# A change to a kernel

A Trainium2 kernel in raw Bass. Each change is traced through the code before it is run; then its result is given, and at the end why.

## The kernel

This version passes the check below.

~~~python
from contextlib import ExitStack
import concourse.bass as bass
from concourse import mybir
P = 128
F32 = mybir.dt.float32
F32R = mybir.dt.float32r
I32 = mybir.dt.int32
ONE_HOT = (4, 13, 18, 19, 20, 21, 22, 23)
ROWS_PER_CHUNK = 125
DIRECT = 6
def feature_order(feats):
    return [f for f in range(feats) if f not in ONE_HOT] + list(ONE_HOT)
def input_order(feats, dense):
    order = feature_order(feats)
    rows = []
    for some in (range(DIRECT, feats), range(1, DIRECT)):
        for n in some:
            for m in range(n):
                a, b = sorted((order[m], order[n]))
                rows.append(b * (b - 1) // 2 + a)
    return rows + list(range(len(rows), len(rows) + dense))
ALU = mybir.AluOpType
ACT = mybir.ActivationFunctionType
def dlrm_tower(nc, dense, ids, idsT, tables, w1, b1, w2, b2, w3, y):
    B, FEATS = ids.shape
    D = tables[0].shape[1]
    DENSE = dense.shape[1]
    H1, H2 = w2.shape
    FLAT = w1.shape[0]
    PAIRS = FEATS * (FEATS - 1) // 2
    assert D == P and FLAT == PAIRS + DENSE
    TILE = P
    TT = 4
    BLOCK = TILE * TT
    BLOCKS = B // BLOCK
    ROWS = 32
    J = P // ROWS
    G = BLOCK // J
    GT = TILE // J
    N = FEATS - DIRECT
    XP = DIRECT * (DIRECT - 1) // 2
    MAIN = PAIRS - XP
    X_AT = P - ROWS
    PER_BANK = 4
    GATHERED = [f for f in range(FEATS) if f not in ONE_HOT]
    GF = len(GATHERED)
    QUADS = -(-GF // PER_BANK)
    HALF = BLOCK // 2
    HT = HALF // TILE
    O = len(ONE_HOT)
    R = ROWS_PER_CHUNK
    CHUNKS = [tables[f].shape[0] // R for f in ONE_HOT]
    MAXC = max(CHUNKS)
    GROUP = 2
    GROUPS = [c // GROUP for c in CHUNKS]
    GROUP_AT = [sum(GROUPS[:o]) for o in range(O + 1)]
    GH = GROUP_AT[O]
    SLOTS = 6
    ID_SLOTS = O // 2
    STEPS = O + HT * QUADS
    STAGES = 4
    assert all(tables[f].shape[0] == R * c and c % GROUP == 0 for f, c in zip(ONE_HOT, CHUNKS))
    assert 2 * GH % SLOTS == 0
    UNIT = PER_BANK
    UNITS = GT // UNIT
    GRAM_BANKS = 3
    ZB = -(-N // PER_BANK)
    KC = -(-MAIN // P)
    MAIN_ROWS = [min(P, MAIN - k * P) for k in range(KC)]
    K_ROWS = MAIN_ROWS[:-1] + [X_AT + XP + DENSE]
    assert MAIN_ROWS[-1] <= X_AT and XP + DENSE <= ROWS and MAIN_ROWS[-1] >= X_AT - ROWS
    C1 = H1 // P
    C2 = H2 // P
    def quad(q):
        return range(q * PER_BANK, min(GF, (q + 1) * PER_BANK))
    X_QUADS = -(-DIRECT // PER_BANK)
    X_PAIRS = [(m, n) for n in range(1, DIRECT) for m in range(n)]
    PRODUCTS = 3
    assert XP % PRODUCTS == 0 and C2 <= KC - 1
    EMBT_BANKS = 3
    def tile_plan(t):
        mine = range(O * t // HT, O * (t + 1) // HT)
        plan = []
        for i, o in enumerate(mine):
            share = range(QUADS * i // len(mine), QUADS * (i + 1) // len(mine))
            plan += [("quad", t, q) for q in share] + [("one_hot", o)]
        return plan
    plans = [tile_plan(t) for t in range(HT)]
    last_plans = [[step for step in plan if step[0] == "quad"] for plan in plans]
    PREPARED = 3
    assert sum(map(len, plans)) == STEPS and STEPS % EMBT_BANKS == 0 and O > PREPARED
    ctx = ExitStack()
    with ctx:
        def sb(name, shape, dt=F32):
            return ctx.enter_context(nc.sbuf_tensor(name, shape, dt))
        def ps(name, shape):
            return ctx.enter_context(nc.psum_tensor(name, shape, F32))
        def sem(name):
            return ctx.enter_context(nc.semaphore(name))
        idx = sb("idx", [P, TT, FEATS], I32)
        extra = sb("extra", [P, TT, XP + DENSE])
        products = sb("products", [P, PRODUCTS, D])
        emb = sb("emb", [P, 2, GF, D])
        tbl_parts = sb("tbl_parts", [R, 2, sum(CHUNKS), D], F32R)
        ids_rows = sb("ids_rows", [R, ID_SLOTS, HALF], I32)
        one_hot = sb("one_hot", [R, SLOTS, GROUP, HALF], F32R)
        row_i = sb("row_i", [R, 1], I32)
        minus_row = sb("minus_row", [R, 1])
        embT = sb("embT", [P, TT, TILE, ROWS])
        gram = sb("gram", [P, N, G])
        flatT = sb("flatT", [P, KC, BLOCK])
        h1T = sb("h1T", [P, C1, BLOCK])
        y_sb = sb("y_sb", [1, BLOCK])
        w1_sb = sb("w1_sb", [P, KC, H1])
        w2_sb = sb("w2_sb", [P, C1, H2])
        w3_sb = sb("w3_sb", [P, C2])
        b1_sb = sb("b1_sb", [P, C1])
        b2_sb = sb("b2_sb", [P, C2])
        ident = sb("ident", [P, P])
        flat = h1T[:, :, :].rearrange("p c n -> p (c n)")[:, 0:J * MAIN].rearrange("p (j k) -> p j k", j=J)
        h2T = flatT
        embT_feats = embT[:, :, :, :].rearrange("p t c f -> p t f c")
        gram_flat = gram[0:R, :, :].rearrange("p n g -> p (n g)")
        stage = [gram_flat[:, 0:MAXC * D], gram_flat[:, MAXC * D:2 * MAXC * D],
                 h1T[0:R, :, :].rearrange("p c n -> p (c n)")[:, 0:MAXC * D],
                 flatT[0:R, :, :].rearrange("p c n -> p (c n)")[:, 0:MAXC * D]]
        part_at = [sum(CHUNKS[:o]) for o in range(O)]
        embT_ps = [ps(f"embT_ps{i}", [P, 512]) for i in range(EMBT_BANKS)]
        gram_ps = [ps(f"gram_ps{i}", [P, 512]) for i in range(GRAM_BANKS)]
        late_ps = [ps(f"late_ps{i}", [P, 512]) for i in range(2)]
        ident_zeroed = sem("ident_zeroed")
        ident_ready = sem("ident_ready")
        pad_zeroed = sem("pad_zeroed")
        weights_loaded = sem("weights_loaded")
        idx_loaded = [sem(f"idx_loaded{t}") for t in range(TT)]
        gathered = [[sem(f"gathered{b}_{q}") for q in range(QUADS)] for b in range(2)]
        gather_allowed = sem("gather_allowed")
        turned = sem("turned")
        row_dotted = sem("row_dotted")
        w1_gap_zeroed = sem("w1_gap_zeroed")
        flatT_gap_zeroed = sem("flatT_gap_zeroed")
        extra_turned = sem("extra_turned")
        extra_ready = sem("extra_ready")
        rows_numbered = sem("rows_numbered")
        minus_row_ready = sem("minus_row_ready")
        ids_relative = sem("ids_relative")
        staged = [sem(f"staged{i}") for i in range(STAGES)]
        high_ready = sem("high_ready")
        low_ready = sem("low_ready")
        ids_loaded = [sem(f"ids_loaded{i}") for i in range(ID_SLOTS)]
        one_hot_built = sem("one_hot_built")
        one_hot_used = sem("one_hot_used")
        embT_ready = sem("embT_ready")
        dotted = sem("dotted")
        gram_ready = sem("gram_ready")
        z_turned = sem("z_turned")
        flat_ready = sem("flat_ready")
        dense_loaded = sem("dense_loaded")
        flat_turned = sem("flat_turned")
        flatT_ready = sem("flatT_ready")
        h1_summed = sem("h1_summed")
        h1_ready = sem("h1_ready")
        h2_summed = sem("h2_summed")
        h2_ready = sem("h2_ready")
        y_summed = sem("y_summed")
        y_ready = sem("y_ready")
        y_stored = sem("y_stored")
        block = ctx.enter_context(nc.Block())
        def each_block(eng, body):
            body(0)
            with eng.Fori(1, BLOCKS - 1) as s:
                body(s)
            body(BLOCKS - 1)
        def last(s):
            return isinstance(s, int) and s == BLOCKS - 1
        def alone(s, half):
            return last(s) and half == 1
        def steps(s, half, t):
            mine = last_plans if alone(s, half) else plans
            before = sum(len(plan) for plan in mine[:t])
            for at, step in enumerate(mine[t], before):
                yield step[0], step[1:], (O + at) % EMBT_BANKS, O + STEPS * (2 * s + half) + at
        def copied(s, half, t):
            return [before for kind, _, _, before in steps(s, half, t) if kind == "quad"][-1] + 1
        def z_after(o):
            return range(min(ZB, max(0, 2 * o - 1)), min(ZB, 2 * o + 1))
        def following(s, half):
            return (s, 1) if half == 0 else (s + 1, 0)
        def first(s):
            return isinstance(s, int) and s == 0
        @block.sync
        def _(sp):
            def load_idx(s, t):
                if not first(s):
                    sp.wait_ge(turned, QUADS * (TT * (s - 1) + t + 1))
                sp.dma_start(idx[:, t, :], ids[bass.ds(s * BLOCK + t * TILE, TILE), :]).then_inc(idx_loaded[t], 16)
            def load_ids(s, half, some):
                for o in some:
                    f = ONE_HOT[o]
                    if not (first(s) and half == 0 and o < ID_SLOTS):
                        sp.wait_ge(one_hot_built, GH * (2 * s + half - (o < ID_SLOTS)) +
                                   GROUP_AT[(o - ID_SLOTS) % O + 1])
                    src = idsT[f:f + 1, bass.ds(s * BLOCK + half * HALF, HALF)].to_broadcast([R, HALF])
                    sp.dma_start(ids_rows[:, o % ID_SLOTS, :], src).then_inc(ids_loaded[o % ID_SLOTS], 16)
            def load_dense(s):
                if not first(s):
                    sp.wait_ge(extra_turned, s)
                src = dense[bass.ds(s * BLOCK, BLOCK), :].rearrange("(t p) f -> p t f", t=TT)
                sp.dma_start(extra[:, :, XP:XP + DENSE], src).then_inc(dense_loaded, 16)
            load_idx(0, 0)
            load_ids(0, 0, range(ID_SLOTS))
            for t in range(1, TT):
                load_idx(0, t)
            load_ids(0, 0, range(ID_SLOTS, O))
            sp.wait_ge(w1_gap_zeroed, 1)
            for k in range(KC):
                sp.dma_start(w1_sb[0:MAIN_ROWS[k], k, :], w1[k * P:k * P + MAIN_ROWS[k], :]).then_inc(weights_loaded, 16)
            sp.dma_start(w1_sb[X_AT:X_AT + XP + DENSE, KC - 1, :], w1[MAIN:FLAT, :]).then_inc(weights_loaded, 16)
            sp.dma_start(w2_sb[:, :, :], w2.rearrange("(k p) n -> p k n", p=P)).then_inc(weights_loaded, 16)
            sp.dma_start(w3_sb[:, :], w3).then_inc(weights_loaded, 16)
            sp.dma_start(b1_sb[:, :], b1).then_inc(weights_loaded, 16)
            sp.dma_start(b2_sb[:, :], b2).then_inc(weights_loaded, 16)
            load_dense(0)
            load_ids(0, 1, range(O))
            with sp.Fori(1, BLOCKS) as s:
                for half in range(2):
                    load_ids(s, half, range(PREPARED))
                    for t in range(half * HT, (half + 1) * HT):
                        load_idx(s, t)
                    if half == 1:
                        load_dense(s)
                    load_ids(s, half, range(PREPARED, O))
        @block.gpsimd
        def _(pool):
            pool.memset(ident[:, :], 0.0).then_inc(ident_zeroed, 1)
            pool.wait_ge(ident_zeroed, 1)
            pool.affine_select(out=ident[:, :], in_=ident[:, :], compare_op=ALU.not_equal, fill=1.0, base=0,
                               pattern=[[-1, P]], channel_multiplier=1).then_inc(ident_ready, 1)
            pool.iota(row_i[:, :], pattern=[[0, 1]], base=0, channel_multiplier=-1).then_inc(rows_numbered, 1)
            def gathers(s):
                for t in range(TT):
                    pool.wait_ge(idx_loaded[t], 16 * (s + 1))
                    for q in range(QUADS):
                        if not (first(s) and t < 2):
                            pool.wait_ge(turned, QUADS * (TT * s + t - 2) + q + 1)
                            if q < X_QUADS:
                                pool.wait_ge(row_dotted, XP * (TT * s + t - 1))
                        pool.sem_inc(gather_allowed, 1)
                        for f in quad(q):
                            pool.indirect_dma_start(
                                emb[:, t % 2, f, :], None, tables[GATHERED[f]][:, :],
                                bass.IndirectOffsetOnAxis(ap=idx[:, t, GATHERED[f]:GATHERED[f] + 1], axis=0),
                            ).then_inc(gathered[t % 2][q], 16)
            each_block(pool, gathers)
        @block.tensor
        def _(pe):
            pe.wait_ge(ident_ready, 1)
            pe.wait_ge(pad_zeroed, TT)
            def bank_free(before):
                if not (isinstance(before, int) and before < EMBT_BANKS):
                    pe.wait_ge(embT_ready, before - EMBT_BANKS + 1)
            def read_one_hot(s, half, o, bank, before):
                bank_free(before)
                if first(s) and half == 0:
                    pe.wait_ge(low_ready, o + 1)
                for i in range(GROUPS[o]):
                    k = GROUP_AT[o] + i
                    pe.wait_ge(one_hot_built, GH * (2 * s + half) + k + 1)
                    for c in range(GROUP):
                        chunk = i * GROUP + c
                        for part in range(2):
                            mm = pe.matmul(embT_ps[bank][:, 0:HALF], tbl_parts[:, part, part_at[o] + chunk, :],
                                           one_hot[:, (half * GH + k) % SLOTS, c, :],
                                           start=(chunk == 0 and part == 0),
                                           stop=(chunk == CHUNKS[o] - 1 and part == 1))
                    mm.then_inc(one_hot_used, 1)
            def turn(s, t, q, bank, before):
                pe.wait_ge(gathered[t % 2][q], 16 * len(quad(q)) * (2 * s + t // 2 + 1))
                bank_free(before)
                for i in range(len(quad(q))):
                    mm = pe.transpose(embT_ps[bank][:, i * P:(i + 1) * P], emb[:, t % 2, q * PER_BANK + i, :],
                                      ident[:, :])
                mm.then_inc(turned, 1)
            def dots(s, t):
                for u in range(UNITS):
                    same = u - GRAM_BANKS if u >= GRAM_BANKS else (UNITS - 1 - u) // GRAM_BANKS * GRAM_BANKS + u - UNITS
                    if not (first(s) and t == 0 and same < 0):
                        pe.wait_ge(gram_ready, UNITS * (TT * s + t) + same + 1)
                    for i in range(UNIT):
                        c = (u * UNIT + i) * J
                        o = gram_ps[u % GRAM_BANKS][:, i * J * N:(i + 1) * J * N]
                        mm = pe.matmul(o, embT[:, t, c:c + J, :], embT[:, t, c:c + J, DIRECT:FEATS],
                                         start=True, stop=True)
                    mm.then_inc(dotted, 1)
            def turn_extra(s):
                pe.wait_ge(row_dotted, XP * TT * (s + 1))
                pe.wait_ge(dense_loaded, 16 * (s + 1))
                if not first(s):
                    pe.wait_ge(*(h2_ready, C2 * s) if last(s) else (h1_ready, C1 * s))
                for t in range(TT):
                    mm = pe.transpose(late_ps[1][0:XP + DENSE, t * P:(t + 1) * P], extra[:, t, :], ident[:, :])
                mm.then_inc(extra_turned, 1)
            def turn_dots(s, z):
                if z == 0:
                    pe.wait_ge(gram_ready, UNITS * TT * (s + 1))
                    pe.wait_ge(extra_ready, s + 1)
                    if not first(s):
                        pe.wait_ge(y_ready, s)
                elif z >= 2:
                    pe.wait_ge(flat_ready, ZB * s + z - 1)
                for i, n in enumerate(range(z * PER_BANK, min(N, (z + 1) * PER_BANK))):
                    mm = pe.transpose(late_ps[(1 + z) % 2][:, i * P:(i + 1) * P], gram[:, n, :], ident[:, :])
                mm.then_inc(z_turned, 1)
            def turn_flat(s):
                pe.wait_ge(flat_ready, ZB * (s + 1))
                for k in range(KC):
                    if k >= 2:
                        pe.wait_ge(flatT_ready, KC * s + k - 1)
                    for j in range(J):
                        mm = pe.transpose(late_ps[(1 + ZB + k) % 2][0:MAIN_ROWS[k], j * P:(j + 1) * P],
                                          flat[:, j, k * P:k * P + MAIN_ROWS[k]], ident[:, :])
                    mm.then_inc(flat_turned, 1)
            def layer1(s):
                pe.wait_ge(flatT_ready, KC * (s + 1))
                pe.wait_ge(extra_ready, s + 1)
                pe.wait_ge(flatT_gap_zeroed, 1)
                for c in range(C1):
                    if c >= 2:
                        pe.wait_ge(h1_ready, C1 * s + c - 1)
                    for k in range(KC):
                        rows = K_ROWS[k]
                        mm = pe.matmul(late_ps[(1 + ZB + KC + c) % 2][:, :], w1_sb[0:rows, k, c * P:(c + 1) * P],
                                       flatT[0:rows, k, :], start=(k == 0), stop=(k == KC - 1))
                    mm.then_inc(h1_summed, 1)
            def layer2(s, after_extra):
                pe.wait_ge(h1_ready, C1 * (s + 1))
                for c in range(C2):
                    if c == 1 and after_extra:
                        pe.wait_ge(extra_ready, s + 2)
                    for k in range(C1):
                        mm = pe.matmul(late_ps[(1 + ZB + KC + C1 + c) % 2][:, :], w2_sb[:, k, c * P:(c + 1) * P],
                                         h1T[:, k, :], start=(k == 0), stop=(k == C1 - 1))
                    mm.then_inc(h2_summed, 1)
            def layer3(s):
                pe.wait_ge(h2_ready, C2 * (s + 1))
                for k in range(C2):
                    mm = pe.matmul(late_ps[(1 + ZB + KC + C1 + C2) % 2][0:1, :], w3_sb[:, k:k + 1], h2T[:, k, :],
                                     start=(k == 0), stop=(k == C2 - 1))
                mm.then_inc(y_summed, 1)
            def tile(s, half, t):
                for kind, what, bank, before in steps(s, half, t):
                    if kind == "quad":
                        turn(s, half * HT + what[0], what[1], bank, before)
                        continue
                    o = what[0]
                    read_one_hot(*following(s, half), o, bank, before)
                    if half == 0 and not first(s):
                        for z in z_after(o):
                            turn_dots(s - 1, z)
                        if o == O - 2:
                            turn_flat(s - 1)
                if half == 0 and t == 1 and not first(s):
                    layer1(s - 1)
                if half == 1 and t == 1:
                    turn_extra(s)
                    if not first(s) and not last(s):
                        layer2(s - 1, True)
                pe.wait_ge(embT_ready, copied(s, half, t))
                dots(s, half * HT + t)
                if alone(s, half) and t == 0:
                    layer2(s - 1, False)
            def body(s):
                for half in range(2):
                    for t in range(HT):
                        tile(s, half, t)
                if first(s):
                    pe.wait_ge(weights_loaded, 16 * (KC + 5))
                else:
                    layer3(s - 1)
            for o in range(O):
                read_one_hot(0, 0, o, o % EMBT_BANKS, o)
            each_block(pe, body)
            for z in range(ZB):
                turn_dots(BLOCKS - 1, z)
            turn_flat(BLOCKS - 1)
            layer1(BLOCKS - 1)
            layer2(BLOCKS - 1, False)
            layer3(BLOCKS - 1)
        @block.vector
        def _(dve):
            dve.memset(w1_sb[X_AT - ROWS:X_AT, KC - 1, :], 0.0).then_inc(w1_gap_zeroed, 1)
            for t in range(TT):
                dve.memset(embT[:, t, :, FEATS:ROWS], 0.0).then_inc(pad_zeroed, 1)
            def split_low(o):
                at = slice(part_at[o], part_at[o] + CHUNKS[o])
                raw = stage[o % STAGES][:, 0:CHUNKS[o] * D].rearrange("p (c d) -> p c d", d=D)
                dve.wait_ge(high_ready, o + 1)
                dve.tensor_tensor(tbl_parts[:, 1, at, :], raw, tbl_parts[:, 0, at, :].bitcast(F32),
                                  ALU.subtract).then_inc(low_ready, 1)
            def build(s, half, o):
                dve.wait_ge(ids_relative, O * (2 * s + half) + o + 1)
                for i in range(GROUPS[o]):
                    k = GROUP_AT[o] + i
                    if not (first(s) and half == 0 and k < SLOTS):
                        dve.wait_ge(one_hot_used, GH * (2 * s + half) + k - SLOTS + 1)
                    for c in range(GROUP):
                        chunk = i * GROUP + c
                        done = dve.tensor_scalar(one_hot[:, (half * GH + k) % SLOTS, c, :],
                                                 ids_rows[:, o % ID_SLOTS, :].bitcast(F32),
                                                 float(R * chunk), None, ALU.is_equal)
                    done.then_inc(one_hot_built, 1)
            def copy_dots(s, z):
                if z == 0 and not first(s):
                    dve.wait_ge(h2_summed, C2 * s)
                dve.wait_ge(z_turned, ZB * s + z + 1)
                for i, n in enumerate(range(DIRECT + z * PER_BANK, DIRECT + min(N, (z + 1) * PER_BANK))):
                    at = n * (n - 1) // 2 - XP
                    done = dve.tensor_copy(
                        flat[:, :, at:at + n],
                        late_ps[(1 + z) % 2][:, i * P:(i + 1) * P].rearrange("p (j m) -> p j m", j=J)[:, :, 0:n])
                done.then_inc(flat_ready, 1)
            def dot_rows(s, t):
                for q in range(X_QUADS):
                    dve.wait_ge(gathered[t % 2][q], 16 * len(quad(q)) * (2 * s + t // 2 + 1))
                if t == 0 and not first(s):
                    dve.wait_ge(extra_turned, s)
                for i, (m, n) in enumerate(X_PAIRS):
                    if not (first(s) and t == 0 and i < PRODUCTS):
                        dve.wait_ge(row_dotted, XP * (TT * s + t) + i - PRODUCTS + 1)
                    dve.tensor_tensor_reduce(
                        out=products[:, i % PRODUCTS, :], in0=emb[:, t % 2, m, :], in1=emb[:, t % 2, n, :],
                        scale=1.0, scalar=0.0, op0=ALU.mult, op1=ALU.add,
                        accum_out=extra[:, t, i:i + 1]).then_inc(row_dotted, 1)
            def tile(s, half, t):
                for kind, what, _, _ in steps(s, half, t):
                    if kind == "one_hot":
                        o = what[0]
                        build(*following(s, half), o)
                        if half == 0 and not first(s) and o >= 1:
                            for z in z_after(o - 1):
                                copy_dots(s - 1, z)
                    if kind == "quad" and what[1] == X_QUADS - 1:
                        dot_rows(s, half * HT + t)
            def body(s):
                for half in range(2):
                    for t in range(HT):
                        tile(s, half, t)
            for o in range(O):
                if o == 0:
                    build(0, 0, o)
                split_low(o)
                if o > 0:
                    build(0, 0, o)
            dve.memset(flatT[X_AT - ROWS:X_AT, KC - 1, :], 0.0).then_inc(flatT_gap_zeroed, 1)
            each_block(dve, body)
            for z in range(ZB):
                copy_dots(BLOCKS - 1, z)
        @block.scalar
        def _(act):
            SPLIT_AHEAD = 2
            def load_table(o):
                f = ONE_HOT[o]
                act.dma_start(stage[o % STAGES][:, 0:CHUNKS[o] * D].rearrange("p (c d) -> p c d", d=D),
                              tables[f].rearrange("(c p) d -> p c d", p=R)).then_inc(staged[o % STAGES], 16)
            def split_high(o):
                raw = stage[o % STAGES][:, 0:CHUNKS[o] * D].rearrange("p (c d) -> p c d", d=D)
                act.wait_ge(staged[o % STAGES], 16 * (o // STAGES + 1))
                act.copy(tbl_parts[:, 0, part_at[o]:part_at[o] + CHUNKS[o], :], raw).then_inc(high_ready, 1)
            def prepare(s, half, o):
                act.wait_ge(ids_loaded[o % ID_SLOTS], 16 * (2 * (2 * s + half) + o // ID_SLOTS + 1))
                ids_of = ids_rows[:, o % ID_SLOTS, :]
                act.activation(ids_of.bitcast(F32), ids_of, ACT.Identity, bias=minus_row[:, :]).then_inc(ids_relative, 1)
            def prepare_after(s, half, o):
                if o + PREPARED < O:
                    prepare(s, half, o + PREPARED)
                elif not alone(s, half):
                    prepare(*following(s, half), o + PREPARED - O)
            def copy_one_hot(s, half, o, bank):
                act.wait_ge(one_hot_used, GH * (2 * s + half) + GROUP_AT[o + 1])
                act.copy(embT_feats[:, half * HT:(half + 1) * HT, GF + o, :],
                         embT_ps[bank][:, 0:HALF].rearrange("p (t c) -> p t c", t=HT)).then_inc(embT_ready, 1)
            def copy_turned(s, t, q, bank):
                n = len(quad(q))
                act.wait_ge(turned, QUADS * (TT * s + t) + q + 1)
                act.copy(embT_feats[:, t, quad(q)[0]:quad(q)[0] + n, :],
                         embT_ps[bank][:, 0:n * P].rearrange("p (f c) -> p f c", f=n)).then_inc(embT_ready, 1)
            def copy_gram(s, t):
                if t == 0 and not first(s):
                    act.wait_ge(z_turned, ZB * s)
                for u in range(UNITS):
                    act.wait_ge(dotted, UNITS * (TT * s + t) + u + 1)
                    g = t * GT + u * UNIT
                    for j in range(J):
                        rows = slice(j * ROWS, (j + 1) * ROWS)
                        src = gram_ps[u % GRAM_BANKS][rows, 0:UNIT * J * N].rearrange(
                            "p (g j n) -> p g j n", g=UNIT, j=J)[:, :, j, :]
                        dst = gram[rows, :, g:g + UNIT].rearrange("p n g -> p g n")
                        done = act.copy(dst, src)
                    done.then_inc(gram_ready, 1)
            def copy_extra(s):
                act.wait_ge(extra_turned, s + 1)
                rows = slice(X_AT, X_AT + XP + DENSE)
                act.copy(flatT[rows, KC - 1, :].rearrange("r (j t g) -> r t g j", j=J, t=TT),
                         late_ps[1][0:XP + DENSE, :].rearrange("r (t g j) -> r t g j", j=J, t=TT),
                         ).then_inc(extra_ready, 1)
            def copy_flat(s):
                for k in range(KC):
                    act.wait_ge(flat_turned, KC * s + k + 1)
                    if k == KC - 1:
                        act.wait_ge(flatT_gap_zeroed, 1)
                    act.copy(flatT[0:MAIN_ROWS[k], k, :],
                             late_ps[(1 + ZB + k) % 2][0:MAIN_ROWS[k], :]).then_inc(flatT_ready, 1)
            def relu1(s):
                for c in range(C1):
                    act.wait_ge(h1_summed, C1 * s + c + 1)
                    act.activation(h1T[:, c, :], late_ps[(1 + ZB + KC + c) % 2][:, :], ACT.Relu,
                                   bias=b1_sb[:, c:c + 1]).then_inc(h1_ready, 1)
            def relu2(s):
                for c in range(C2):
                    act.wait_ge(h2_summed, C2 * s + c + 1)
                    act.activation(h2T[:, c, :], late_ps[(1 + ZB + KC + C1 + c) % 2][:, :], ACT.Relu,
                                   bias=b2_sb[:, c:c + 1]).then_inc(h2_ready, 1)
            def store(s):
                act.wait_ge(y_summed, s + 1)
                if not first(s):
                    act.wait_ge(y_stored, 16 * s)
                act.copy(y_sb[0:1, :].rearrange("a (g j) -> a j g", j=J),
                         late_ps[(1 + ZB + KC + C1 + C2) % 2][0:1, :].rearrange("a (j g) -> a j g", j=J),
                         ).then_inc(y_ready, 1)
                act.wait_ge(y_ready, s + 1)
                act.dma_start(y[bass.ds(s * BLOCK, BLOCK), :].rearrange("n a -> a n"),
                              y_sb[0:1, :]).then_inc(y_stored, 16)
            def tile(s, half, t):
                for kind, what, bank, _ in steps(s, half, t):
                    if kind == "quad":
                        copy_turned(s, half * HT + what[0], what[1], bank)
                        continue
                    o = what[0]
                    copy_one_hot(*following(s, half), o, bank)
                    prepare_after(*following(s, half), o)
                    if half == 0 and not first(s) and o == O - 2:
                        copy_flat(s - 1)
                if half == 0 and t == 1 and not first(s):
                    relu1(s - 1)
                if half == 1 and t == 1:
                    copy_extra(s)
                    if not first(s) and not last(s):
                        relu2(s - 1)
                copy_gram(s, half * HT + t)
                if alone(s, half) and t == 0:
                    relu2(s - 1)
            def body(s):
                for half in range(2):
                    if not (first(s) and half == 0):
                        act.wait_ge(dotted, UNITS * HT * (2 * s + half))
                    for t in range(HT):
                        tile(s, half, t)
                if first(s):
                    act.wait_ge(weights_loaded, 16 * (KC + 5))
                else:
                    store(s - 1)
            for o in range(STAGES):
                load_table(o)
            act.wait_ge(rows_numbered, 1)
            act.copy(minus_row[:, :], row_i[:, :]).then_inc(minus_row_ready, 1)
            act.wait_ge(minus_row_ready, 1)
            for o in range(SPLIT_AHEAD):
                split_high(o)
                prepare(0, 0, o)
            for o in range(SPLIT_AHEAD, PREPARED):
                prepare(0, 0, o)
            for o in range(O):
                if o + SPLIT_AHEAD < O:
                    split_high(o + SPLIT_AHEAD)
                copy_one_hot(0, 0, o, o % EMBT_BANKS)
                prepare_after(0, 0, o)
                if o + STAGES < O:
                    load_table(o + STAGES)
            act.wait_ge(low_ready, O)
            each_block(act, body)
            copy_flat(BLOCKS - 1)
            relu1(BLOCKS - 1)
            relu2(BLOCKS - 1)
            store(BLOCKS - 1)
            act.wait_ge(y_stored, 16 * BLOCKS)
def kernel(**inputs):
    import numpy as np
    import concourse.bacc as bacc
    from concourse.bass_utils import run_bass_kernel_spmd
    arrays = {name: np.ascontiguousarray(a) for name, a in inputs.items()}
    for name in ("b_top1", "b_top2", "W_top3"):
        arrays[name] = np.ascontiguousarray(arrays[name].reshape(-1, P).T)
    order = input_order(arrays["ids"].shape[1], arrays["dense_ctx"].shape[1])
    arrays["W_top1"] = np.ascontiguousarray(arrays["W_top1"][order])
    arrays["idsT"] = np.ascontiguousarray(arrays["ids"].T)
    nc = bacc.Bacc("TRN2", target_bir_lowering=False, num_devices=1)
    ap = {name: nc.dram_tensor(f"in_{name}", a.shape, mybir.dt.from_np(a.dtype), kind="ExternalInput").ap()
          for name, a in arrays.items()}
    feats = arrays["ids"].shape[1]
    y = nc.dram_tensor("out_y", (arrays["ids"].shape[0], 1), F32, kind="ExternalOutput").ap()
    dlrm_tower(nc, ap["dense_ctx"], ap["ids"], ap["idsT"], [ap[f"tbl_{f}"] for f in range(feats)], ap["W_top1"], ap["b_top1"],
               ap["W_top2"], ap["b_top2"], ap["W_top3"], y)
    r = run_bass_kernel_spmd(nc, [{f"in_{name}": a for name, a in arrays.items()}], core_ids=[0])
    return r.results[0]["out_y"]
~~~

## The check

Each version is built for the chip and then run in the instruction-level simulator with its race detector on. The run must end, and the outputs must be finite and agree with the reference within bounds. A version can fail by a data race, a semaphore race, a deadlock, NaN or inf, wrong values, a read of memory that it has not written, or a refusal by the build. The simulator fills memory that was never written with NaN and refuses most reads of bytes that still belong to an earlier tile.

## Change 1, to the kernel above

~~~diff
--- before.py
+++ after.py
@@ -55,7 +55,7 @@
     GROUPS = [c // GROUP for c in CHUNKS]
     GROUP_AT = [sum(GROUPS[:o]) for o in range(O + 1)]
     GH = GROUP_AT[O]
-    SLOTS = 6
+    SLOTS = 3
     ID_SLOTS = O // 2
     STEPS = O + HT * QUADS
     STAGES = 4
@@ -446,11 +446,8 @@
                     for t in range(HT):
                         tile(s, half, t)
             for o in range(O):
-                if o == 0:
-                    build(0, 0, o)
                 split_low(o)
-                if o > 0:
-                    build(0, 0, o)
+                build(0, 0, o)
             dve.memset(flatT[X_AT - ROWS:X_AT, KC - 1, :], 0.0).then_inc(flatT_gap_zeroed, 1)
             each_block(dve, body)
             for z in range(ZB):
~~~

### Trace

1. Hunk 1: `SLOTS = 6` becomes `3`. It alters the second dim of `one_hot`, the assert `2 * GH % SLOTS == 0`, the slot index `(half * GH + k) % SLOTS` in `build` and `read_one_hot`, the guard `k < SLOTS`, and the wait `one_hot_used >= ... + k - SLOTS + 1`. Hunk 2: in the Vector prologue `split_low(0)` now precedes `build(0, 0, 0)`; for o>0 the order stays. It touches `high_ready`, `low_ready`, `ids_relative`, `one_hot_used` and `one_hot_built`.

2. Does the assert hold? The table shapes are not printed. The old assert required 2*GH divisible by 6, so GH is divisible by 3; 2*GH is then divisible by 3. The `one_hot` tile shrinks, so space and shapes raise nothing.

3. Do slots rotate without a break across halves? GH % 3 = 0, so both sides use slot k % 3 in either half. Global group number g = GH*(2s+half)+k also gives g % 3. Continuity holds at half and block ends.

4. Is reuse guarded? First trips: k=0,1,2 write slots 0,1,2 with no wait. k=3 writes slot 0 and waits `one_hot_used >= 1`, which is group 0. At s=0, half=1, k=0 the wait is GH-2, meaning group GH-3 used, the last user of slot 0. Middle block s, k=5: the wait is 2*GH*s+3, so group k=2 is used, slot 2. The increment sits on the last matmul of the group, and matmuls complete in program order, so both parts and both chunks are read by then. `pe.wait_ge(one_hot_built, ...)` covers the read side. No overwrite is left.

5. Prologue cycle? `split_low(0)` waits `high_ready >= 1`. Scalar does `split_high(0)` after only its own `staged[0]` DMA, with no wait on a Vector semaphore before it. Then `build(0)` waits `ids_relative >= 1`, given by `prepare(0,0,0)` from the SP load of slot 0, also unguarded. If GROUPS[0] exceeds 3, k=3 needs TensorE to use group 0; that needs `low_ready >= 1`, and `split_low(0)` is now ahead of the build. This closes the cycle that the old order would have opened with few slots.

6. Later prologue trips. `split_low(2)` needs `high_ready` 3, issued before `copy_one_hot(0)`. `split_low(3)` needs the `split_high(3)` that follows `copy_one_hot(0)` and `prepare(0,0,3)`; these need only table 0 built and used, and ids slot 3, loaded at the start. At o=7, `split_high(7)` comes after `copy_one_hot(4)`, satisfied by `build(4)`. `load_table(4)` overwrites `stage[0]` after `copy_one_hot(0)`, whose `one_hot_used` follows TensorE's `low_ready >= 1`, so `split_low(0)` has read it.

7. Can ids loading stall with a Vector engine that runs less far ahead? `prepare(o+3)` needs slot (o+3)%4, reloaded after table o-1 is built; Scalar has by then seen table o used. At a half change, SP's `load_idx(s, t)` waits for turns of block s-1 tiles that precede the half in which ids 3..7 of that half are needed. `load_dense(s)` waits `extra_turned >= s`, from the end of block s-1, before half (s,1) is consumed. Both are behind TensorE's position.

8. Does TensorE, ahead of reading table o, need Vector work placed after `build(o)`? Before `read_one_hot(o)` come `turn_dots` for z up to 2o-2, which need `flat_ready` for the copy of z = 2o-4. Vector copies `z_after(o-2)`, ending at 2o-4, right after `build(o-1)`. For o=2: z=2 needs copy 0, made after `build(1)`. `turn_flat` follows table 6; N is at most 26 with 32 rows, so ZB is at most 7, and z=6 is copied after `build(4)`. No cycle arises even at one slot of lead per group.

9. `dot_rows`? Gathers of tile t wait `row_dotted` of tile t-2, whose Vector step lies in an earlier tile. `turn_extra(s)` needs all rows, after every build step of the block. The last half has only quads in `last_plans`. `copy_dots` z=0 waits `h2_summed` of a layer issued in the preceding block.

10. Other aliases (`flat` on `h1T`, `stage[3]` on `flatT`) keep their waits: the gap memset still follows all `split_low` calls, and Scalar still waits `low_ready >= O`. No semaphore gained a new incrementing engine.

11. Weighing: the riskiest access is the earlier rewrite of a `one_hot` slot, closed by `one_hot_used >= GH*(2s+half)+k-2`; the riskiest cycle is in the prologue, closed by `split_low(o)` before `build(0, 0, o)`. The forecast is a pass, with less overlap.

Verdict before the run: it passes the check (chance of passing: 94 in 100).

### Result

The version passed the check.

## Why change 1 passed

A near version deadlocked:

~~~text
DeadlockException: Deadlock detected!
simulate(): machine quiescent with 11 timeline(s) still parked — deadlock:
  Core 0: DVE waits for PE, PE waits for DVE.
  The program has branches, so an instruction said to be still to come may never run.
  Core 0: DVE is stuck at I-3689 (TensorScalarPtr, kernel.py:408): one_hot_used (Sem139) is 0 and must be >= 1. PE I-1219 (Matmult, kernel.py:272) would add 1, but comes 4 instructions after I-1215, where PE is stuck; 197 more instructions would add to it.
[cut]
~~~

From that version to this one:

~~~diff
--- before.py
+++ after.py
@@ -447,9 +447,6 @@
                         tile(s, half, t)
             for o in range(O):
-                if o == 0:
-                    build(0, 0, o)
                 split_low(o)
-                if o > 0:
-                    build(0, 0, o)
+                build(0, 0, o)
             dve.memset(flatT[X_AT - ROWS:X_AT, KC - 1, :], 0.0).then_inc(flatT_gap_zeroed, 1)
             each_block(dve, body)
~~~

The place most easily broken is the prologue. With `SLOTS = 3`, `build` of group k=3 waits for `one_hot_used >= 1`, so TensorE must finish group 0 first. TensorE reads table 0 only after `pe.wait_ge(low_ready, o + 1)`, and `low_ready` comes from Vector's own `split_low(0)`.

Vector runs its instructions in order. In the near version `build(0, 0, 0)` stands before `split_low(0)`. The message shows it parked there: "one_hot_used (Sem139) is 0 and must be >= 1", with PE stuck at I-1215, before I-1219 that would add 1. The message does not name PE's semaphore; it is likely `low_ready`. A stall with the count at 0 also implies that table 0 has more than three groups, since otherwise the k=3 build would follow `split_low(0)`.

The passing order puts `split_low(o)` first. It needs only `high_ready`, which for table 0 needs the staged DMA and, ahead of it in Scalar's order, `rows_numbered` from GpSimd and Scalar's own `minus_row_ready`. None of these waits on Vector, so `low_ready` rises before Vector can block on a slot. With six slots the old order passed, so table 0 did not need a seventh group.

Slot reuse stays ordered by the `k - SLOTS + 1` wait, and GH divisible by 3 keeps the rotation unbroken. The deciding rule comes from the code's waits and the in-order queue; the message confirms the cycle.

On a chip. No chip run of this version is shown, and a pass in the simulator leaves that open.

The trace in hindsight. The forecast was right. Step 5 decided it: it named the cycle of `one_hot_used` and `low_ready` that the old order would open, and the line order that closes it. One detail of step 5 is false: `split_high(0)` does not come after only the `staged[0]` DMA, since Scalar first waits for `rows_numbered` and `minus_row_ready`. Neither depends on Vector, so the conclusion of the step stands. The counts in steps 4, 6, 7 and 8 hold when redone, for instance GH-2 at s=0, half=1, k=0, and copy z=6 after `build(4)`. Step 5 left open whether `GROUPS[0]` exceeds 3, since the table shapes are not printed; the near version's deadlock settles that it does. The divisibility of 2*GH in step 2 rested on the passing assert, which is sound.

To carry over. When a ring of slots is made smaller, find the first fill that must now wait for a consumer, and check that everything the consumer needs from the filling engine is issued before that wait.
